# A change to a kernel

A Trainium2 kernel in raw Bass. Each change is traced through the code before it is run; then its result is given, and at the end why.

## The inputs

From the reference program:

~~~python
kernel_name = 'mk_adj_resnorm_d2_adj_256_531f40'
~~~

The reference program's inputs, by name, type and shape:

~~~text
x: float32 [8, 2048, 256]
adj: int32 [8, 2048, 2048]
L0_gnn_W: float32 [512, 256]
L0_gnn_b: float32 [256]
L1_gnn_W: float32 [256, 256]
L1_gnn_a1: float32 [32]
L1_gnn_a2: float32 [32]
L1_gnn_edge_emb: float32 [50, 8]
L1_gnn_ln_gamma: float32 [256]
L1_gnn_ln_beta: float32 [256]
~~~

## The kernel

This version passes the check below. Parts that the changes do not touch are left out, as marked.

~~~python
import numpy as np
import concourse.bass as bass
from concourse import mybir
from contextlib import ExitStack
F32 = mybir.dt.float32
BF16 = mybir.dt.bfloat16
I32 = mybir.dt.int32
ALU = mybir.AluOpType
ACT = mybir.ActivationFunctionType
AX = mybir.AxisListType.X
P = 128
B, N, C = 8, 2048, 256
H, DH = 8, 32
T = N // P
TILES = B * T
TOP = 25
WORDS = 32
PART = T // 2
LISTED = [24, 8]
DCODE = 32
CH = N // 8
CAND = 8 * 8
GROUP = 4
GN = GROUP * P
GROUPS = TILES // GROUP
PAYS = 2 * GROUP
PLACE = C
XROW = C + 1
OWN = XROW + CAND
DEG = OWN + 1
ROW = C + H
SENT = DEG + 1
MARK = 4096.0
FIRST = 143 * P - 1
FAR = -1.0e30
LOWEST = -3.0e38
EPS = 1e-5
SLOTS = [24, 13, 12, 11, 10, 10, 9, 9, 8, 8, 7, 7, 6, 6, 5, 4]
WIDEST = max(SLOTS)
FULL = 16
TOPS = 32
PACKED = P // TOPS
GATHERS = [FULL + (SLOTS[0] - FULL) // PACKED] + SLOTS[1:]
PAIRS = [(1, 2), (5, 7)]
HALF = P // 2
LATER = T + 7
AHEAD = T + 7
IDX_LEAD = (4, 2)
LAG0 = 9
LAG1 = 5
ROUNDS = TILES + LATER + 4
FLAGS_AT = TILES + 2
LAST = TILES - T
RING = 61
# ... lines 55 to 57 left out
CONSTS = 48
ORDER1 = [6, 14, 11, 0, 2, 4, 13, 15, 1, 3, 5, 8, 10, 7, 9, 12]
def tile0(i):
    return i // T, i % T
def tile1(j):
    b, w = j // T, j % T
    return b, (w if b == B - 1 else ORDER1[w])
def ranked_in(r):
    n = r + AHEAD
    return n // GROUP if 0 <= n < TILES and n % GROUP == GROUP - 1 else None
def in_step(k):
    g, m = k // GROUP, k % GROUP
    if g == GROUP - 1:
        return T
    return GROUP * g + GROUP + m // 2
def out_ready(b):
    return b * T + T - 1 + LATER + 4 + 3
# ... lines 75 to 89 left out
PERMS, PERMS_OF_STEP, PERMS_OF = order_perms()
PERM_AT = {x: k for k, x in enumerate(PERMS)}
ROUND_OF = {PERMS[k]: r for r in range(ROUNDS) for k in PERMS_OF[r]}
def fins_in(r):
    return [k // GROUP for k in range(0, (B - 1) * T, GROUP) if ROUND_OF["out", k] == r + 1]
def place_tiles():
    at, order = 0, []
    where, before = {}, {}
# ... lines 98 to 113 left out
RING_AT, RING_FREE = place_tiles()
def pair_of(layer, i):
    u = (tile1(i) if layer else tile0(i))[1]
    for c, pair in enumerate(PAIRS):
        if u in pair:
            there = [k for k in range(i - i % T, i) if (tile1(k) if layer else tile0(k))[1] in pair]
            return c, pair.index(u), bool(there)
    return None
def gathers(layer, i):
    pair = pair_of(layer, i)
    return GATHERS[(tile1(i) if layer else tile0(i))[1]] - (1 if pair and pair[2] else 0)
def gathered(layer, i):
    return 16 * sum(gathers(layer, k) for k in range(i % 4, i + 1, 4))
def pair_before(layer, i):
    return max((k for k in range(i) if pair_of(layer, k) and pair_of(layer, k)[2]), default=None)
def build(nc, x, adj, w0, b0, w1, a1, a2, emb, gamma, beta, out):
    ctx = ExitStack()
    with ctx:
        def sb(name, shape, dt=F32):
            return ctx.enter_context(nc.sbuf_tensor(name, shape, dt))
        def pb(name, shape):
            return ctx.enter_context(nc.psum_tensor(name, shape, F32))
        def sem(name):
            return ctx.enter_context(nc.semaphore(name))
        sorted_d = [nc.dram_tensor(f"sorted_d{b}", (N, SENT), F32).ap() for b in range(B)]
        nat_d = [nc.dram_tensor(f"nat_d{b}", (N, XROW), F32).ap() for b in range(B)]
        table_d = [nc.dram_tensor(f"table_d{b}", (N, ROW), F32).ap() for b in range(B)]
        fin_d = [nc.dram_tensor(f"fin_d{b}", (N, C), F32).ap() for b in range(B - 1)]
        x_rows = x.rearrange("b n c -> (b n) c")
        adj_rows = adj.rearrange("b n m -> (b n) m")
        out_rows = out.rearrange("b n c -> (b n) c")
        adj_i = [sb(f"adj_i{q}", [P, N], I32) for q in range(2)]
        adj_h = [sb(f"adj_h{q}", [P, N], BF16) for q in range(2)]
        lst = sb("lst", [P, PART * LISTED[0]])
# ... lines 148 to 153 left out
        pay = sb("pay", [P, PAYS * SENT])
        pick = [sb(f"pick{q}", [P, GN]) for q in range(2)]
        srt = [sb(f"srt{q}", [P, SENT]) for q in range(2)]
        rank_i = sb("rank_i", [P, T], I32)
        own_first = sb("own_first", [P, T * (SENT - OWN)])
        own_in = sb("own_in", [P, TILES])
        fin = sb("fin", [P, GROUP * C])
        turned_out = [sb(f"turned_out{q}", [P, C]) for q in range(2)]
        idx_raw = sb("idx_raw", [P, PART * (SENT - XROW)])
        idx = [sb(f"idx{q}", [P, PART * sum(LISTED)], I32) for q in range(3)]
        top = [sb(f"top{q}", [P, 2], I32) for q in range(3)]
        pair_i = [sb(f"pair_i{q}", [P, len(PAIRS)], I32) for q in range(3)]
        pair_s = [sb(f"pair_s{layer}", [P, ROW]) for layer in range(2)]
        own_out = sb("own_out", [P, T], I32)
        bad = sb("bad", [P, 3 * T])
        bad_t = sb("bad_t", [P, 1])
        flag_in = sb("flag_in", [P, B])
        flag_i = sb("flag_i", [1, B + 1], I32)
        degf = [sb(f"degf{q}", [P, T]) for q in range(3)]
        has = sb("has", [P, 6])
        ring = sb("ring", [P, RING * ROW])
        xs = [sb(f"xs{q}", [P, C]) for q in range(4)]
        agg = [sb(f"agg{q}", [P, C]) for q in range(2)]
# ... lines 177 to 190 left out
        z2 = sb("z2", [P, C])
        neg = sb("neg", [P, C])
        y2 = sb("y2", [P, C])
        res = [sb(f"res{q}", [P, C]) for q in range(4)]
        stats = sb("stats", [P, 18])
        mv = sb("mv", [P, 6])
        var = sb("var", [P, 3])
        std = sb("std", [P, 3])
        rstd = sb("rstd", [P, 3])
        w0_s = sb("w0_s", [P, 4, C])
        w1_s = sb("w1_s", [P, 2, ROW + H])
        b0_s = sb("b0_s", [1, C])
        emb_s = sb("emb_s", [P, H])
        a1_s = sb("a1_s", [P, DH])
        a2_s = sb("a2_s", [P, DH])
        gam = sb("gam", [P, C])
        bet = sb("bet", [P, C])
        ident = sb("ident", [P, P])
        ones = sb("ones", [P, P])
        ones_h = sb("ones_h", [P, P], BF16)
        below_h = sb("below_h", [P, P], BF16)
        c_i = sb("c_i", [P, 2 * DCODE + PAYS + 1 + B], I32)
        drev = sb("drev", [P, DCODE])
        kno = sb("kno", [P, DCODE])
        count = sb("count", [P, GN])
        quad_i = sb("quad_i", [P, 1], I32)
        quad = sb("quad", [P, 1])
        slots_c = sb("slots_c", [P, T])
        least_c = sb("least_c", [P, T])
        graph_base = sb("graph_base", [P, B])
        cols_i = ring[:, 0:N].bitcast(I32)
        lead_i = ring[0:64, N:N + N // 8].bitcast(I32)
        parts_h = ring[0:64, 2 * N:2 * N + N // 2].bitcast(BF16)
        mark_h = ring[:, 3 * N:3 * N + P // 2].bitcast(BF16)
        cols_h = x1k[:, 0:N // 2]
        count_i = ring[:, 4 * N:4 * N + GN].bitcast(I32)
        pay3 = pay[:, :].rearrange("p (t k) -> p t k", k=SENT)
        g_heat = ring[:, 0:N]
        g_mask = pay[:, 0:N]
        g_rows = ring[:, N:N + TOP * C]
        g_tab = ring[:, N + TOP * C:N + TOP * C + T * ROW]
        g_x1 = x1k[:, 0:T * C]
        g_value = x1k[:, T * C:T * C + N]
        g_heat_t = adj_i[1][:, :].bitcast(F32)
        g_top = sb("g_top", [P, WORDS])
        g_fill = sb("g_fill", [P, WORDS])
        g_idx = sb("g_idx", [P, WORDS], I32)
        g_deg = sb("g_deg", [P, T])
        g_lone = sb("g_lone", [P, 2])
        g_self = sb("g_self", [P, T * H])
        g_sums = sb("g_sums", [P, H])
        g_peak = sb("g_peak", [P, 1])
        score_p = [pb(f"score_p{h}", [P, N // 2]) for h in range(2)]
        turn_p = pb("turn_p", [P, 2 * C])
        lin_p = pb("lin_p", [P, 2 * C])
        code_p = score_p[0][:, :].bitcast(BF16)
        perm_p = score_p[1][:, 0:2 * C]
        pr = score_p[1][:, 2 * C:2 * C + WIDEST * H]
        wh_p = pb("wh_p", [P, 2 * C])
        att_p = pb("att_p", [P, 2 * C])
        x1_p = att_p[:, C:2 * C]
        score_banks = [score_p[0][:, 0:512], score_p[0][:, 512:1024], score_p[1][:, 512:1024],
                       lin_p[:, :], wh_p[:, :], att_p[:, :]]
        BANKS = len(score_banks)
        def score(n, c):
            return score_banks[(4 * n + c) % BANKS]
        weights_ld = sem("weights_ld")
        consts_done = sem("consts_done")
        parts_ready = sem("parts_ready")
        weights_done = sem("weights_done")
        adj_ld = [sem(f"adj_ld{q}") for q in range(2)]
        cast_done = sem("cast_done")
        cast_used = sem("cast_used")
        score_ready = sem("score_ready")
        score_used = sem("score_used")
        onehot_ready = sem("onehot_ready")
        tot_ready = sem("tot_ready")
        tot_copied = sem("tot_copied")
        rank_ready = sem("rank_ready")
        rank_used = sem("rank_used")
        place_put = sem("place_put")
        nat_st = [sem(f"nat_st{q}") for q in range(2)]
        pay_ld = [sem(f"pay_ld{q}") for q in range(2)]
        pick_ready = sem("pick_ready")
        permuted = sem("permuted")
        perm_copied = sem("perm_copied")
# ... lines 277 to 350 left out
        def need(eng, s, value):
            if value > 0:
                eng.wait_ge(s, value)
        def take(eng, s, count=1):
            eng.wait_ge(s, count)
            eng.sem_clear(s)
        def ring_tile(layer, i):
            u = (tile1(i) if layer else tile0(i))[1]
            width = ROW if layer else XROW
            at = RING_AT[layer, i] * ROW
            return ring[:, at:at + SLOTS[u] * width]
        def x1_at(i):
            return x1k[:, i % X1_KEPT * C:(i % X1_KEPT + 1) * C]
        def idx_word(u, word):
            part = u // PART
            return part * PART * LISTED[0] + u % PART * LISTED[part] + word
        def idx_at(b, u, word):
            if u == 0 and FULL <= word < GATHERS[0]:
                return top[b % 3][:, word - FULL:word - FULL + 1]
            at = idx_word(u, word)
            return idx[b % 3][:, at:at + 1]
        def idx_part(b, part):
            wide = LISTED[part]
            at = idx_word(part * PART, 0)
            return idx[b % 3][:, at:at + PART * wide].rearrange("p (u k) -> p u k", k=wide)
        def rank_at(g):
            return turn_p[:, 0:P] if GROUP * g + GROUP - 1 < AHEAD else lin_p[:, C:C + P]
        def first(i):
            return 0 <= i < TILES
        def pay_used(eng, g):
            if 0 <= g < GROUP:
                eng.wait_ge(scattered[g % 2], 16 * GROUP * (g // 2 + 1))
            elif g >= GROUP:
                eng.wait_ge(permuted, PERM_AT["in", GROUP * g + GROUP - 1] + 1)
# ... lines 385 to 400 left out
        def _(sp):
            def load_adj(k):
                q = k % 2
                need(sp, cast_done, k - 1)
                sp.dma_start(adj_i[q][:, :], adj_rows[k * P:(k + 1) * P, :]).then_inc(adj_ld[q], 16)
            def store_table(i):
                b, u = tile0(i)
                sp.wait_ge(tab_ready, i + 1)
                sp.dma_start(table_d[b][u * P:(u + 1) * P, :], tab[i % 4][:, :]).then_inc(tab_st[i % 4], 16)
            def store_perm(x):
                kind, k = PERMS[x]
                sp.wait_ge(perm_copied, x + 1)
                if kind == "in":
                    b, g, m = k // T, k // GROUP % GROUP, k % GROUP
                    rows = sorted_d[b].rearrange("(m p g) c -> g m p c", p=P, g=GROUP)
                    sp.dma_start(rows[g, m], srt[k % 2][:, :]).then_inc(srt_out[k % 2], 16)
                else:
                    sp.dma_start(out_rows[k * P:(k + 1) * P, :], turned_out[k % 2][:, :]).then_inc(out_st[k % 2], 16)
            def store_final(j):
                b, u = tile1(j)
                sp.wait_ge(final_ready, j + 1)
                sp.dma_start(fin_d[b][u * P:(u + 1) * P, :], res[j % 4][:, :]).then_inc(final_out[j % 4], 16)
            def load_fin(k):
                b, g = k // GROUP, k % GROUP
                for q in range(4):
                    sp.wait_ge(final_out[q], 16 * (T // 4) * (b + 1))
                if k:
                    sp.wait_ge(permuted, PERM_AT["out", GROUP * k - 1] + 1)
                sp.dma_start(fin[:, :].rearrange("p (m c) -> p m c", c=C),
                             fin_d[b].rearrange("(m p g) c -> g p m c", p=P, g=GROUP)[g]).then_inc(fin_ld, 16)
            def load_idx(b, part):
                for q in range(2):
                    if b:
                        sp.wait_ge(srt_out[q], 16 * (T // 2) * b)
                    else:
                        sp.wait_ge(scattered[q], 16 * GROUP * (GROUP // 2))
                need(sp, idx_ready, 2 * b + part)
                sp.dma_start(idx_raw[:, :].rearrange("p (u k) -> p u k", k=SENT - XROW),
                             sorted_d[b][part * PART * P:(part + 1) * PART * P, XROW:SENT]
                             .rearrange("(u p) k -> p u k", p=P)).then_inc(idx_ld, 16)
            def load_pay(g):
                pay_used(sp, g - 2)
                if g >= 2:
                    sp.wait_ge(nat_st[g % 2], 16 * (g // 2))
                sp.dma_start(pay3[:, GROUP * (g % 2):GROUP * (g % 2 + 1), 0:C],
                             x_rows[g * GN:(g + 1) * GN, :].rearrange("(t p) c -> p t c", p=P)).then_inc(pay_ld[g % 2], 16)
            def store_places(g):
                b, at = g // GROUP, g % GROUP * GN
                sp.wait_ge(pay_ld[g % 2], 16 * (g // 2 + 1))
                sp.wait_ge(place_put, g + 1)
                sp.dma_start(nat_d[b][at:at + GN, :].rearrange("(t p) c -> p t c", p=P),
                             pay3[:, GROUP * (g % 2):GROUP * (g % 2 + 1), 0:XROW]).then_inc(nat_st[g % 2], 16)
            def load_self(i):
                need(sp, z_ready, i - 3)
                b, u = tile0(i)
                sp.dma_start(xs[i % 4][:, :], sorted_d[b][u * P:(u + 1) * P, 0:C]).then_inc(xs_ld[i % 4], 16)
# ... lines 457 to 460 left out
            sp.dma_start(b0_s[:, :], b0.rearrange("(a n) -> a n", a=1)).then_inc(weights_ld, 16)
            sp.dma_start(a1_s[:, :], a1.rearrange("(a n) -> a n", a=1).broadcast_to([P, DH])).then_inc(weights_ld, 16)
            sp.dma_start(a2_s[:, :], a2.rearrange("(a n) -> a n", a=1).broadcast_to([P, DH])).then_inc(weights_ld, 16)
            sp.dma_start(gam[:, :], gamma.rearrange("(a n) -> a n", a=1).broadcast_to([P, C])).then_inc(weights_ld, 16)
            sp.dma_start(bet[:, :], beta.rearrange("(a n) -> a n", a=1).broadcast_to([P, C])).then_inc(weights_ld, 16)
            sp.dma_start(emb_s[:, :], emb[1:2, :].broadcast_to([P, H])).then_inc(weights_ld, 16)
            load_adj(2)
            load_pay(0)
# ... lines 469 to 485 left out
            for r in range(ROUNDS):
# ... lines 487 to 500 left out
                if n % GROUP == 2 and n // GROUP + 1 < GROUPS:
                    load_pay(n // GROUP + 1)
                for part in range(2):
                    b, u = (r + IDX_LEAD[part] + 1) // T, (r + IDX_LEAD[part] + 1) % T
                    if u == 0 and 1 <= b < B:
                        load_idx(b, part)
                for k in fins_in(r):
                    load_fin(k)
# ... lines 509 to 532 left out
        def _(pool):
            steps = 0
            def step(last):
                nonlocal steps
                steps += 1
                last.then_inc(consts_done, 1)
                pool.wait_ge(consts_done, steps)
            step(pool.memset(mark_h, 0.0))
            step(pool.memset(ones_h[:, :], 1.0))
            step(pool.affine_select(out=mark_h, in_=mark_h, compare_op=ALU.not_equal,
                                    fill=MARK, base=0, pattern=[[-1, P]], channel_multiplier=1))
            step(pool.iota(lead_i[0:1, :], pattern=[[-8, N // 8]], base=N, channel_multiplier=0))
            step(pool.iota(lead_i[32:33, 0:8], pattern=[[-1, 8]], base=0, channel_multiplier=0))
            assert steps == CONSTS0
            step(pool.memset(ident[:, :], 0.0))
            step(pool.memset(ones[:, :], 1.0))
            for u in range(T):
                step(pool.memset(slots_c[:, u:u + 1], float(SLOTS[u] if u else FULL)))
            step(pool.memset(slots_c[0:TOPS, 0:1], float(SLOTS[0])))
            for u in sum(PAIRS, ()):
                step(pool.memset(slots_c[HALF:P, u:u + 1], float(SLOTS[u] - 1)))
            step(pool.memset(least_c[:, :], 0.5))
            step(pool.memset(least_c[:, T - 1:T], -1.0))
            step(pool.memset(below_h[:, :], 1.0))
            step(pool.iota(c_i[:, 0:DCODE], pattern=[[-1, DCODE]], base=DCODE - 1, channel_multiplier=0))
            step(pool.iota(c_i[:, DCODE:2 * DCODE], pattern=[[1, DCODE]], base=0, channel_multiplier=0))
            step(pool.iota(c_i[:, 2 * DCODE:2 * DCODE + PAYS], pattern=[[0, 2], [P, GROUP]], base=0,
                           channel_multiplier=1))
            step(pool.iota(c_i[:, 2 * DCODE + PAYS:2 * DCODE + PAYS + 1], pattern=[[0, 1]], base=0,
                           channel_multiplier=1))
            step(pool.iota(c_i[:, 2 * DCODE + PAYS + 1:2 * DCODE + PAYS + 1 + B], pattern=[[N, B]], base=0,
                           channel_multiplier=0))
            step(pool.iota(count_i, pattern=[[1, GN]], base=0, channel_multiplier=0))
            step(pool.affine_select(out=ident[:, :], in_=ident[:, :], compare_op=ALU.not_equal,
                                    fill=1.0, base=0, pattern=[[-1, P]], channel_multiplier=1))
            step(pool.tensor_copy(drev[:, :], c_i[:, 0:DCODE]))
            step(pool.tensor_copy(kno[:, :], c_i[:, DCODE:2 * DCODE]))
            step(pool.memset(kno[:, 0:1], -1.0))
            step(pool.tensor_copy(pay3[:, :, OWN], c_i[:, 2 * DCODE:2 * DCODE + PAYS]))
            step(pool.tensor_copy(graph_base[:, :], c_i[:, 2 * DCODE + PAYS + 1:2 * DCODE + PAYS + 1 + B]))
            step(pool.tensor_copy(count[:, :], count_i))
            step(pool.affine_select(out=below_h[:, :], in_=below_h[:, :], compare_op=ALU.is_gt,
                                    fill=0.0, base=0, pattern=[[1, P]], channel_multiplier=-1))
            assert steps == CONSTS1
            step(pool.iota(cols_i, pattern=[[-1, N]], base=FIRST, channel_multiplier=0))
            step(pool.tensor_scalar(cols_i, cols_i, 65536.0, None, ALU.mult))
            step(pool.tensor_copy(cols_h.bitcast(BF16), ring[:, 0:N]))
            assert steps == CONSTS
            def gather(layer, i):
                b, u = tile1(i) if layer else tile0(i)
                width = ROW if layer else XROW
                source = table_d[b] if layer else nat_d[b]
                need(pool, agg_ready, RING_FREE[layer, i][0])
                need(pool, att_ready, RING_FREE[layer, i][1])
                to = ring_tile(layer, i)
                if layer == 0:
                    if u % PART == 0:
                        pool.wait_ge(idx_ready, 2 * b + u // PART + 1)
                    if u == 0:
                        for q in range(2):
                            pool.wait_ge(nat_st[q], 16 * (GROUP // 2) * (b + 1))
                elif i % T == 0:
                    pool.wait_ge(idx_local, b + 1)
                    for q in range(4):
                        pool.wait_ge(tab_st[q], 16 * (T // 4) * (b + 1))
# ... lines 598 to 612 left out
            def scatter_out(j):
                b, u = tile1(j)
                pool.wait_ge(final_ready, j + 1)
                pool.indirect_dma_start(
                    out=out_rows, out_offset=bass.IndirectOffsetOnAxis(ap=own_out[:, u:u + 1], axis=0),
                    in_=res[j % 4][:, :], in_offset=None, bounds_check=None).then_inc(last_out[j % 4], 16)
            def scatter_rows(g):
                pool.wait_ge(rank_put, g + 1)
                pool.wait_ge(pay_ld[g % 2], 16 * (g // 2 + 1))
                for t in range(GROUP):
                    pool.indirect_dma_start(
                        out=sorted_d[0], out_offset=bass.IndirectOffsetOnAxis(
                            ap=rank_i[:, GROUP * g + t:GROUP * g + t + 1], axis=0),
                        in_=pay3[:, GROUP * (g % 2) + t, :], in_offset=None,
                        bounds_check=None).then_inc(scattered[g % 2], 16)
# ... lines 628 to 639 left out
            def body(b):
                take(pool, g_go)
                pool.iota(adj_i[1][:, :], pattern=[[-1, N]], base=int(MARK) + N, channel_multiplier=0)
                pool.drain()
                pool.tensor_copy(g_value, adj_i[1][:, :])
# ... lines 645 to 659 left out
            def cast(n):
                act.wait_ge(adj_ld[n % 2], 16 * (n // 2 + 1))
                if n < T + 2:
                    need(act, score_ready, 4 * (n - 1))
                else:
                    need(act, cast_used, n - 1 - T)
                pay_used(act, n // GROUP - 2)
                act.activation(adj_h[n % 2][:, :], adj_i[n % 2][:, :], ACT.Copy,
                               accum_out=pay3[:, n % PAYS, DEG:DEG + 1]).then_inc(cast_done, 1)
            def totals(g):
                act.wait_ge(tot_ready, g + 1)
                act.activation(tot_s[:, :], rank_at(g)[:, 0:1], ACT.Copy).then_inc(tot_copied, 1)
            def copy_perm(x):
                kind, k = PERMS[x]
                act.wait_ge(permuted, x + 1)
                if kind == "in":
                    need(act, srt_out[k % 2], 16 * ((k - T) // 2))
                    act.activation(own_in[:, k:k + 1], perm_p[:, OWN:OWN + 1], ACT.Copy)
                    act.activation(srt[k % 2][:, :], perm_p[:, 0:SENT], ACT.Copy).then_inc(perm_copied, 1)
                else:
                    need(act, out_st[k % 2], 16 * (k // 2))
                    act.activation(turned_out[k % 2][:, :], perm_p[:, 0:C], ACT.Copy).then_inc(perm_copied, 1)
            def turn(i):
                act.wait_ge(turned, i + 1)
                need(act, lin_ready, i - 1)
                act.activation(h_t[i % 2][:, 0:C], turn_p[:, 0:C], ACT.Copy)
                act.activation(h_t[i % 2][:, C:2 * C], turn_p[:, C:2 * C], ACT.Relu).then_inc(h_ready, 1)
            def turn_x1(i):
                b, u = tile0(i)
                act.wait_ge(x1_turned, i + 1)
                need(act, wh_ready, i - 1)
                for c in range(2):
                    last = act.activation(x1_t[i % 2][:, P * c:P * (c + 1)], x1_p[:, P * c:P * (c + 1)], ACT.Copy,
                                          accum_out=xsum[b % 2][:, c * T + u:c * T + u + 1])
                last.then_inc(x1t_ready, 1)
            def table(i):
                b, u = tile0(i)
                act.wait_ge(wh_ready, i + 1)
                need(act, tab_st[i % 4], 16 * (i // 4))
                act.activation(tab[i % 4][:, :], wh_p[:, 0:ROW], ACT.Copy)
                act.activation(self_s[b % 3][:, u * H:(u + 1) * H], wh_p[:, ROW:ROW + H], ACT.Copy)\
                    .then_inc(tab_ready, 1)
            def mean(b):
                act.wait_ge(mean_summed, b + 1)
                act.activation(mean_wh[:, :], turn_p[:, 0:C], ACT.Copy, scale=1.0 / N)\
                    .then_inc(mean_ready, 1)
            def copy_att(j):
                act.wait_ge(att_ready, j + 1)
                act.activation(att_s[j % 2][:, :], att_p[:, 0:C], ACT.Copy).then_inc(att_copied, 1)
            def exps(j):
                w = SLOTS[tile1(j)[1]] * H
                act.wait_ge(logits_ready, j + 1)
                act.activation(pr[:, 0:w], e[:, 0:w], ACT.Exp).then_inc(exp_ready, 1)
            def elu(j):
                act.wait_ge(z2_ready, j + 1)
                act.activation(neg[:, :], z2[:, :], ACT.Relu, scale=-1.0)
                act.drain()
                act.activation(neg[:, :], neg[:, :], ACT.Exp, scale=-1.0).then_inc(elu_ready, 1)
            def roots(r):
                act.wait_ge(var_ready, r + 1)
                act.activation(std[:, :], var[:, :], ACT.Sqrt).then_inc(std_ready, 1)
# ... lines 721 to 797 left out
        def _(pe):
            def mark(n):
                pe.wait_ge(cast_done, n + 1)
                for c in range(4):
                    at = slice(512 * c, 512 * (c + 1))
                    need(pe, score_used, 4 * n + c - BANKS + 1)
                    pe.matmul(score(n, c), mark_h, adj_h[n % 2][:, at], start=True, stop=False)
                    pe.matmul(score(n, c), ones_h[0:64, :], parts_h[:, at], start=False, stop=True)\
                        .then_inc(score_ready, 1)
            def ranks(g):
                pe.wait_ge(onehot_ready, g + 1)
                pe.matmul(rank_at(g)[:, 0:1], onehot[:, :], ones_h[:, 0:1], start=True, stop=True).then_inc(tot_ready, 1)
                pe.wait_ge(tot_copied, g + 1)
                pe.matmul(rank_at(g), tot_s[:, 0:1].broadcast_to([P, P]), below_h[:, :], start=True, stop=False)
                pe.matmul(rank_at(g), below_h[:, :], onehot[:, :], start=False, stop=True).then_inc(rank_ready, 1)
            def permute(x):
                kind, k = PERMS[x]
                pe.wait_ge(pick_ready, x + 1)
                need(pe, perm_copied, x)
                if kind == "in":
# ... lines 818 to 828 left out
            def turn(i):
                pe.wait_ge(agg_ready, i + 1)
                pe.wait_ge(xs_ld[i % 4], 16 * (i // 4 + 1))
                need(pe, h_ready, i)
                for c in range(2):
                    pe.transpose(turn_p[:, P * c:P * (c + 1)], xs[i % 4][:, P * c:P * (c + 1)], ident[:, :])
                for c in range(2):
                    last = pe.transpose(turn_p[:, P * (c + 2):P * (c + 3)],
                                        agg[i % 2][:, P * c:P * (c + 1)], ident[:, :])
                last.then_inc(turned, 1)
            def linear(i):
                pe.wait_ge(h_ready, i + 1)
                need(pe, z_ready, i)
                if ranked_in(i) is not None:
                    pe.wait_ge(rank_used, ranked_in(i) + 1)
                pe.matmul(lin_p[:, 0:C], ones[0:1, :], b0_s[0:1, :], start=True, stop=False)
                for c in range(4):
                    last = pe.matmul(lin_p[:, 0:C], h_t[i % 2][:, P * c:P * (c + 1)], w0_s[:, c, :],
                                     start=False, stop=(c == 3))
                last.then_inc(lin_ready, 1)
            def turn_x1(i):
                pe.wait_ge(x1_ready, i + 1)
                need(pe, x1t_ready, i)
                for c in range(2):
                    last = pe.transpose(x1_p[:, P * c:P * (c + 1)],
                                        x1_at(i)[:, P * c:P * (c + 1)], ident[:, :])
                last.then_inc(x1_turned, 1)
            def heads(i):
                pe.wait_ge(x1t_ready, i + 1)
                need(pe, tab_ready, i)
                for c in range(2):
                    last = pe.matmul(wh_p[:, 0:ROW + H], x1_t[i % 2][:, P * c:P * (c + 1)], w1_s[:, c, :],
                                     start=(c == 0), stop=(c == 1))
                last.then_inc(wh_ready, 1)
            def mean(b):
                pe.wait_ge(xsum_ready, b + 1)
                for c in range(2):
                    last = pe.matmul(turn_p[:, 0:C], xmean[:, c:c + 1].broadcast_to([P, P]), w1_s[:, c, 0:C],
                                     start=(c == 0), stop=(c == 1))
                last.then_inc(mean_summed, 1)
# ... lines 869 to 927 left out
            def body(b):
# ... lines 929 to 956 left out
                with pe.Fori(0, T) as t:
                    for h in range(H):
                        take(pe, g_head)
                        for c in range(T):
                            last = pe.matmul(
                                score_p[c // 8][:, P * (c % 8):P * (c % 8 + 1)],
                                g_tab[:, c * ROW + C + h:c * ROW + C + h + 1].broadcast_to([P, P]),
                                ident[:, :], start=True, stop=True)
                        last.then_inc(g_row, 1)
# ... lines 966 to 979 left out
        def _(dve):
            v = nc.vector
            def settle():
                v.drain()
            def normal(dst, src, j):
                return v.tensor_scalar(dst, src, mv[:, 2 * j:2 * j + 1], rstd[:, j:j + 1],
                                       ALU.subtract, ALU.mult)
            def score_weights():
                dve.wait_ge(weights_ld, 16 * 8)
                settle()
                for a_s, to in ((a2_s, C), (a1_s, ROW)):
                    for c in range(2):
                        prod = rprod[:, C * c:C * (c + 1)].rearrange("p (h d) -> p h d", d=DH)
                        v.tensor_tensor(prod, w1_s[:, c, 0:C].rearrange("p (h d) -> p h d", d=DH),
                                        a_s[:, :].unsqueeze(1).broadcast_to([P, H, DH]), ALU.mult)
                    settle()
                    for c in range(2):
# ... lines 997 to 1000 left out
            def top_lists(src, put, rounds):
                for r in range(rounds):
                    v.max(put(r), src)
                    settle()
                    if r < rounds - 1:
                        v.match_replace(src, put(r), src, 0.0)
                        settle()
            def mark(n):
                dve.wait_ge(cast_done, n + 1)
                v.tensor_tensor(adj_h[n % 2][:, :], adj_h[n % 2][:, :], code_p, ALU.mult)
            def best(n, c):
                return pay3[:, n % PAYS, XROW + 8 * c:XROW + 8 * c + 8]
            def free_pay(n):
                if n % GROUP == 0:
                    pay_used(dve, n // GROUP - 2)
            def chunks(n):
                free_pay(n)
                for c in range(8):
                    last = v.max(best(n, c), adj_h[n % 2][:, CH * c:CH * (c + 1)])
                last.then_inc(cast_used, 1)
            def search(n):
                mark(n)
                settle()
                chunks(n)
            def search_first(n):
                free_pay(n)
                for c in range(4):
                    dve.wait_ge(score_ready, 4 * n + c + 1)
                    v.max(best(n, 2 * c), score(n, c)[:, 0:CH])
                    v.max(best(n, 2 * c + 1), score(n, c)[:, CH:2 * CH]).then_inc(score_used, 1)
            def degree_codes(g):
                settle()
                dve.wait_ge(cast_done, GROUP * g + GROUP)
                counts = pay3[:, GROUP * (g % 2):GROUP * (g % 2 + 1), DEG]
                v.tensor_scalar(degc[:, :], counts, float(DCODE - 1), None, ALU.min)
                settle()
                v.tensor_tensor(onehot[:, :].rearrange("p (d t) -> p d t", t=GROUP),
                                degc[:, :].unsqueeze(1).broadcast_to([P, DCODE, GROUP]),
                                drev[:, :].unsqueeze(2).broadcast_to([P, DCODE, GROUP]), ALU.is_equal)\
                    .then_inc(onehot_ready, 1)
            def rank_rows(g):
# ... lines 1042 to 1044 left out
                settle()
                mine = rank[:, GROUP * g:GROUP * (g + 1)]
                v.tensor_reduce(mine, rprod[:, 0:P].rearrange("p (d t) -> p t d", t=GROUP), AX, ALU.add)
                settle()
                need(dve, nat_st[g % 2], 16 * (g // 2))
                v.tensor_scalar(pay3[:, GROUP * (g % 2):GROUP * (g % 2 + 1), PLACE], mine, float(GROUP),
                                float(g % GROUP), ALU.mult, ALU.add).then_inc(place_put, 1)
                if g < GROUP:
                    v.tensor_scalar(rank_i[:, GROUP * g:GROUP * (g + 1)], mine, float(GROUP), float(g),
                                    ALU.mult, ALU.add).then_inc(rank_put, 1)
            def pick_rows(x):
                kind, k = PERMS[x]
                need(dve, permuted, x - 1)
                there = pick[x % 2][:, :].rearrange("p (t c) -> p t c", c=P)
                if kind == "in":
                    g, part = k // GROUP, k % GROUP
                    mine = rank[:, GROUP * g:GROUP * (g + 1)]
                else:
                    g, part = k // GROUP, k % GROUP
                    if g < GROUP:
                        dve.wait_ge(own_ld, 16)
                        own = own_first[:, :].rearrange("p (k c) -> p k c", c=SENT - OWN)[:, :, 0]
                    else:
                        dve.wait_ge(perm_copied, PERM_AT["in", GROUP * g + GROUP - 1] + 1)
                        own = own_in
                    mine = own[:, GROUP * g:GROUP * (g + 1)]
                v.tensor_tensor(there, mine.unsqueeze(2).broadcast_to([P, GROUP, P]),
                                count[:, P * part:P * (part + 1)].unsqueeze(1).broadcast_to([P, GROUP, P]),
                                ALU.is_equal).then_inc(pick_ready, 1)
            def index_rows(b, part):
                q = b % 3
                at = part * PART
                wide = LISTED[part]
                raw = idx_raw[:, :].rearrange("p (u k) -> p u k", k=SENT - XROW)
                l3 = lst[:, 0:PART * wide].rearrange("p (u k) -> p u k", k=wide)
                f3 = rprod[:, 0:PART * wide].rearrange("p (u k) -> p u k", k=wide)
                b3 = rprod[:, 0:PART * wide].bitcast(I32).rearrange("p (u k) -> p u k", k=wide)
                i3 = idx_part(b, part)
                none = 0.0 if b else MARK
                rounds = [-(-SLOTS[at + u] // 8) for u in range(PART)]
                settle()
                dve.wait_ge(idx_ld, 16 * (2 * b + part + 1))
                for x in range(max(rounds)):
                    for u in range(PART):
                        if x < rounds[u]:
                            v.max(l3[:, u, 8 * x:8 * x + 8], raw[:, u, 0:CAND])
                        elif x < wide // 8:
                            v.memset(l3[:, u, 8 * x:8 * x + 8], 0.0)
                    settle()
                    again = [u for u in range(PART) if x + 1 < rounds[u]]
                    for u in again:
                        v.match_replace(raw[:, u, 0:CAND], l3[:, u, 8 * x:8 * x + 8], raw[:, u, 0:CAND], 0.0)
                    if again:
                        settle()
                v.tensor_scalar(f3, l3, none, None, ALU.is_gt)
                v.tensor_copy(degf[q][:, at:at + PART], raw[:, :, DEG - XROW])
                if b == B - 1:
                    v.tensor_scalar(own_out[:, at:at + PART], raw[:, :, OWN - XROW], quad[:, 0:1], float(b * N),
                                    ALU.add, ALU.add)
                settle()
                v.tensor_reduce(found[:, at:at + PART], f3, AX, ALU.add)
                settle()
                v.tensor_tensor(bad[:, 2 * T + at:2 * T + at + PART], found[:, at:at + PART],
                                degf[q][:, at:at + PART], ALU.is_lt)
                v.scalar_tensor_tensor(f3, l3, none, l3[:, :, 0:1].broadcast_to([P, PART, wide]),
                                       ALU.is_le, ALU.mult)
                settle()
                if b == 0:
                    v.scalar_tensor_tensor(l3, l3, none, l3, ALU.is_gt, ALU.mult)
                    settle()
                v.tensor_tensor(f3, l3, f3, ALU.add)
                settle()
                if b == 0:
                    v.tensor_scalar(l3, f3, -1.0, MARK + N, ALU.mult, ALU.add)
                else:
                    v.tensor_scalar(l3, b3, -1.0 / 65536, float(FIRST), ALU.mult, ALU.add)
                settle()
                v.tensor_scalar(i3, l3, float(N - 1), None, ALU.min)
                settle()
                if part == 0:
                    for z in range(PACKED):
                        word = idx_word(0, FULL + 2 * z)
                        v.tensor_copy(top[q][TOPS * z:TOPS * (z + 1), :], idx[q][0:TOPS, word:word + 2])
                    for c, pair in enumerate(PAIRS):
                        for z, u in enumerate(pair):
                            word = idx_word(u, SLOTS[u] - 1)
                            v.tensor_copy(pair_i[q][HALF * z:HALF * (z + 1), c:c + 1], idx[q][0:HALF, word:word + 1])
                v.drain().then_inc(idx_ready, 1)
            def index_places(i, rows):
                b, u = tile0(i)
                q, pair = b % 3, pair_of(0, i)
                places = rows.rearrange("p (k c) -> p c k", c=XROW)[:, PLACE, :]
                n = FULL if u == 0 else SLOTS[u] - 1 if pair else SLOTS[u]
                last = v.tensor_copy(idx_part(b, u // PART)[:, u % PART, 0:n], places[:, 0:n])
                if u == 0:
                    v.tensor_copy(top[q][:, :], places[:, FULL:FULL + 2])
                if pair and not pair[2]:
                    v.tensor_copy(pair_i[q][:, pair[0]:pair[0] + 1], pair_s[0][:, PLACE:PLACE + 1])
                if u == T - 1:
                    last.then_inc(idx_local, 1)
            def check_graph(b):
                q = b % 3
                v.tensor_tensor(bad[:, 0:T], degf[q][:, :], slots_c[:, :], ALU.is_gt)
                v.tensor_tensor(bad[:, T:2 * T], degf[q][:, :], least_c[:, :], ALU.is_lt)
                v.tensor_scalar(has[:, 2 * q:2 * q + 1], degf[q][:, T - 1:T], 0.5, None, ALU.is_gt)
                v.tensor_scalar(has[:, 2 * q + 1:2 * q + 2], degf[q][:, T - 1:T], 0.5, None, ALU.is_lt)
                settle()
                v.tensor_reduce(flag_in[:, b:b + 1], bad[:, :], AX, ALU.max)
                settle()
            def unpack(rows, width):
                for q in range(1, PACKED):
                    v.tensor_copy(rows[0:TOPS, (FULL + 2 * q) * width:(FULL + 2 * q + 2) * width],
                                  rows[TOPS * q:TOPS * (q + 1), FULL * width:(FULL + 2) * width])
            def unpair(layer, i, rows, width):
                u, s = (tile1(i) if layer else tile0(i))[1], pair_of(layer, i)[1]
                last = slice((SLOTS[u] - 1) * width, SLOTS[u] * width)
                v.tensor_copy(rows[0:HALF, last], pair_s[layer][HALF * s:HALF * (s + 1), 0:width])
                v.tensor_copy(rows[HALF:P, last], rows[HALF:P, 0:width])
# ... lines 1163 to 1186 left out
            def graph_terms(b):
                q = b % 3
                settle()
                dve.wait_ge(tab_ready, T * (b + 1))
                v.tensor_reduce(xmean[:, :], xsum[b % 2][:, :].rearrange("p (c t) -> p c t", t=T), AX, ALU.add)\
                    .then_inc(xsum_ready, 1)
                s3 = self_s[q][:, :].rearrange("p (u h) -> p u h", h=H)
                v.tensor_tensor(s3, s3, emb_s[:, :].unsqueeze(1).broadcast_to([P, T, H]), ALU.add)
                v.tensor_tensor(val[b % 2][:, :].rearrange("p (u k) -> p u k", k=WIDEST),
                                degf[q][:, :].unsqueeze(2).broadcast_to([P, T, WIDEST]),
                                kno[:, 0:WIDEST].unsqueeze(1).broadcast_to([P, T, WIDEST]), ALU.is_gt)
                settle()
            def steps(r):
# ... lines 1200 to 1234 left out
                if first(j):
                    dve.wait_ge(rows_ld[1][j % 4], gathered(1, j))
                    own = self_s[b % 3][:, u * H:(u + 1) * H]
                    if u == 0:
                        unpack(ring_tile(1, j), ROW)
                        settle()
                        v.tensor_tensor(e3[0:TOPS, FULL:, :], g3[0:TOPS, FULL:, C:ROW], own[0:TOPS, :]
                                        .unsqueeze(1).broadcast_to([TOPS, k - FULL, H]), ALU.add)
                    if pair_of(1, j):
                        unpair(1, j, ring_tile(1, j), ROW)
                        settle()
                    w = k if u else FULL
                    v.tensor_tensor(e3[:, 0:w, :], g3[:, 0:w, C:ROW],
                                    own.unsqueeze(1).broadcast_to([P, w, H]), ALU.add)
                    settle()
                    v.scalar_tensor_tensor(ev, ev, 0.2, ev, ALU.mult, ALU.max)
                    settle()
                    v.tensor_reduce(mx[:, :], e3.rearrange("p k h -> p h k"), AX, ALU.max)
                    settle()
                    v.tensor_tensor(e3, e3, mx[:, :].unsqueeze(1).broadcast_to([P, k, H]), ALU.subtract)\
                        .then_inc(logits_ready, 1)
                if first(j2):
# ... lines 1257 to 1273 left out
                if first(i2):
                    dve.wait_ge(lin_ready, i2 + 1)
                    v.scalar_tensor_tensor(z0[:, :], lin_p[:, 0:C], 0.0, xs[i2 % 4][:, :],
                                           ALU.max, ALU.add).then_inc(z_ready, 1)
                if first(j2):
# ... lines 1279 to 1289 left out
                settle()
                for x, there in enumerate((i2, j2, j3)):
                    if first(there):
                        v.bn_aggr(mv[:, 2 * x:2 * x + 2], stats[:, 6 * x:6 * x + 6])
                if first(j):
                    p3 = pr[:, 0:k * H].rearrange("p (k h) -> p k h", h=H)
                    g4 = g3[:, :, 0:C].rearrange("p k (h d) -> p k h d", d=DH)
                    dve.wait_ge(exp_ready, j + 1)
                    v.tensor_tensor(p3, p3, val[b % 2][:, u * WIDEST:u * WIDEST + k].unsqueeze(2)
                                    .broadcast_to([P, k, H]), ALU.mult)
                settle()
                v.tensor_scalar(var[:, :], mv[:, :].rearrange("p (j k) -> p j k", k=2)[:, :, 1], EPS, None, ALU.add)\
                    .then_inc(var_ready, 1)
                if first(j):
# ... lines 1304 to 1306 left out
                    settle()
                    v.tensor_tensor(p3, p3, su[:, :].unsqueeze(1).broadcast_to([P, k, H]), ALU.mult)
                    settle()
                    w = k if u else FULL
                    if u == 0:
                        v.tensor_tensor(g4[0:TOPS, FULL:], g4[0:TOPS, FULL:], p3[0:TOPS, FULL:, :].unsqueeze(3)
                                        .broadcast_to([TOPS, k - FULL, H, DH]), ALU.mult)
                        settle()
                    v.tensor_tensor(g4[:, 0:w], g4[:, 0:w], p3[:, 0:w, :].unsqueeze(3)
                                    .broadcast_to([P, w, H, DH]), ALU.mult).then_inc(weighted, 1)
            v.memset(parts_h, 0.0)
            settle()
            dve.wait_ge(consts_done, CONSTS0)
            v.tensor_copy(parts_h[0:1, :].rearrange("p (q k) -> p q k", k=8),
                          lead_i[0:1, :].unsqueeze(2).broadcast_to([1, N // 8, 8]))
            v.tensor_copy(parts_h[32:33, :].rearrange("p (q k) -> p q k", k=8),
                          lead_i[32:33, 0:8].unsqueeze(1).broadcast_to([1, N // 8, 8]))
            v.drain().then_inc(parts_ready, 1)
            v.memset(mv[:, :], 1.0)
            v.memset(e[:, FULL * H:], FAR)
            for n in range(AHEAD):
                if n == T:
                    settle()
                    dve.wait_ge(consts_done, CONSTS)
                    v.tensor_copy(score_p[0][:, :], cols_h)
                    settle()
                for x in PERMS_OF_STEP[n]:
                    pick_rows(x)
                if n == GROUP - 1:
                    dve.wait_ge(consts_done, CONSTS1)
                    v.tensor_scalar(quad_i[:, :], c_i[:, 2 * DCODE + PAYS:2 * DCODE + PAYS + 1], GROUP - 1, None,
                                    ALU.bitwise_and)
                    settle()
                    v.tensor_scalar(quad[:, :], quad_i[:, :], float(GN), None, ALU.mult)
                if n % GROUP == GROUP - 1:
                    degree_codes(n // GROUP)
                if n < T:
                    search_first(n)
                else:
                    search(n)
                if n % GROUP == GROUP - 1:
                    rank_rows(n // GROUP)
                if n in (T + 1, T + 2):
                    index_rows(0, n - T - 1)
                if n == T + 2:
                    score_weights()
            mark(AHEAD)
            settle()
            for r in range(ROUNDS):
                j, n = r - LATER, r + AHEAD
# ... lines 1357 to 1361 left out
                steps(r)
                for part in range(2):
                    b = (r + IDX_LEAD[part]) // T
                    if (r + IDX_LEAD[part]) % T == 0 and 1 <= b < B:
                        index_rows(b, part)
                if r == FLAGS_AT:
                    v.drain().then_inc(flag_put, 1)
# ... lines 1369 to 1375 left out
            def layernorm(src):
                v.bn_stats(stats[:, 0:6], src)
                settle()
                v.bn_aggr(mv[:, 0:2], stats[:, 0:6])
                settle()
                v.tensor_scalar(var[:, 0:1], mv[:, 1:2], EPS, None, ALU.add)
                v.drain().then_inc(g_var, 1)
                take(dve, g_std)
                v.reciprocal(rstd[:, 0:1], std[:, 0:1])
                settle()
            def body(b):
                take(dve, g_value_ready)
                with dve.Fori(0, T) as t:
# ... lines 1389 to 1396 left out
                    v.scalar_tensor_tensor(g_fill[:, :], g_top[:, :], MARK,
                                           g_top[:, 0:1].broadcast_to([P, WORDS]), ALU.is_le, ALU.mult)
                    settle()
                    v.scalar_tensor_tensor(g_top[:, :], g_top[:, :], MARK, g_top[:, :], ALU.is_gt, ALU.mult)
                    settle()
                    v.tensor_tensor(g_top[:, :], g_top[:, :], g_fill[:, :], ALU.add)
                    v.tensor_scalar(g_lone[:, 0:1], g_deg[:, bass.ds(t, 1)], 0.5, None, ALU.is_gt)
                    v.tensor_scalar(g_lone[:, 1:2], g_deg[:, bass.ds(t, 1)], float(TOP), LOWEST,
                                    ALU.is_gt, ALU.mult)
                    settle()
                    v.tensor_scalar(g_top[:, :], g_top[:, :], -1.0, MARK + N, ALU.mult, ALU.add)
                    settle()
                    v.tensor_scalar(g_top[:, :], g_top[:, :], float(N - 1), None, ALU.min)
                    settle()
                    v.tensor_scalar(g_idx[:, :], g_top[:, :], graph_base[:, bass.ds(b, 1)], None, ALU.add)
# ... lines 1412 to 1418 left out
                    take(dve, g_lin)
                    v.scalar_tensor_tensor(z0[:, :], lin_p[:, 0:C], 0.0, xs[0][:, :], ALU.max, ALU.add)
                    settle()
                    layernorm(z0[:, :])
# ... lines 1423 to 1431 left out
                with dve.Fori(0, T) as t:
                    take(dve, g_adj)
                    v.tensor_scalar(g_mask, adj_i[0][:, :], -FAR, FAR, ALU.mult, ALU.add)
                    with dve.Fori(0, H) as h:
                        v.drain().then_inc(g_head, 1)
                        take(dve, g_row)
                        for g in range(2):
                            v.tensor_scalar(g_heat[:, 1024 * g:1024 * (g + 1)], score_p[g][:, :],
                                            g_self[:, bass.ds(t * H + h, 1)], None, ALU.add)
                        settle()
# ... lines 1442 to 1477 left out
_INS = ["x", "adj", "L0_gnn_W", "L0_gnn_b", "L1_gnn_W", "L1_gnn_a1", "L1_gnn_a2",
        "L1_gnn_edge_emb", "L1_gnn_ln_gamma", "L1_gnn_ln_beta"]
def kernel(**inputs):
# ... lines 1481 to 1486 left out
    for name in _INS:
        a = _np.ascontiguousarray(inputs[name])
        arrays[f"in_{name}_dram"] = a
        args.append(nc.dram_tensor(f"in_{name}_dram", a.shape, _mybir.dt.from_np(a.dtype),
                                   kind="ExternalInput").ap())
    out = nc.dram_tensor("out_dram", (B, N, C), _mybir.dt.float32, kind="ExternalOutput").ap()
# ... lines 1493 to 1496 left out
~~~

## The check

Each version is built for the chip and then run in the instruction-level simulator with its race detector on. The run must end, and the outputs must be finite and agree with the reference within bounds. A version can fail by a data race, a semaphore race, a deadlock, NaN or inf, wrong values, a read of memory that it has not written, or a refusal by the build. The simulator fills memory that was never written with NaN and refuses most reads of bytes that still belong to an earlier tile. The race detector takes semaphore waits and drains, with what follows from them, as order. Queue order serves between TensorE's matmuls and transposes, except in the row-tile case below; on another engine it does not order a compute instruction's write after an earlier compute instruction's read, whatever the distance. It also counts as data races, when nothing orders them, two engines on one PSUM bank and 32-partition quadrant, reads included; two matmuls from different row tiles of one tiling mode into one bank and quadrant; and two Pool instructions in which different Q7 cores both read or both write the same 16 partitions, the cores being counted from each operand's start partition. A wait on an engine's compute instruction covers its earlier compute instructions. Most reads of SBUF or PSUM bytes last written under another tensor's name are refused, padding included.

## Change 1, to the kernel above

~~~diff
--- before.py
+++ after.py
@@ -212,7 +212,6 @@
         c_i = sb("c_i", [P, 2 * DCODE + PAYS + 1 + B], I32)
         drev = sb("drev", [P, DCODE])
         kno = sb("kno", [P, DCODE])
-        count = sb("count", [P, GN])
         quad_i = sb("quad_i", [P, 1], I32)
         quad = sb("quad", [P, 1])
         slots_c = sb("slots_c", [P, T])
@@ -223,7 +222,8 @@
         parts_h = ring[0:64, 2 * N:2 * N + N // 2].bitcast(BF16)
         mark_h = ring[:, 3 * N:3 * N + P // 2].bitcast(BF16)
         cols_h = x1k[:, 0:N // 2]
-        count_i = ring[:, 4 * N:4 * N + GN].bitcast(I32)
+        count_i = ring[:, 4 * N:4 * N + P].bitcast(I32)
+        count_f = ring[:, 4 * N + P:4 * N + 2 * P]
         pay3 = pay[:, :].rearrange("p (t k) -> p t k", k=SENT)
         g_heat = ring[:, 0:N]
         g_mask = pay[:, 0:N]
@@ -247,6 +247,7 @@
         perm_p = score_p[1][:, 0:2 * C]
         pr = score_p[1][:, 2 * C:2 * C + WIDEST * H]
         wh_p = pb("wh_p", [P, 2 * C])
+        count = lin_p[:, C + P:C + 2 * P]
         att_p = pb("att_p", [P, 2 * C])
         x1_p = att_p[:, C:2 * C]
         score_banks = [score_p[0][:, 0:512], score_p[0][:, 512:1024], score_p[1][:, 512:1024],
@@ -562,7 +563,7 @@
                            channel_multiplier=1))
             step(pool.iota(c_i[:, 2 * DCODE + PAYS + 1:2 * DCODE + PAYS + 1 + B], pattern=[[N, B]], base=0,
                            channel_multiplier=0))
-            step(pool.iota(count_i, pattern=[[1, GN]], base=0, channel_multiplier=0))
+            step(pool.iota(count_i, pattern=[[1, P]], base=0, channel_multiplier=0))
             step(pool.affine_select(out=ident[:, :], in_=ident[:, :], compare_op=ALU.not_equal,
                                     fill=1.0, base=0, pattern=[[-1, P]], channel_multiplier=1))
             step(pool.tensor_copy(drev[:, :], c_i[:, 0:DCODE]))
@@ -570,7 +571,7 @@
             step(pool.memset(kno[:, 0:1], -1.0))
             step(pool.tensor_copy(pay3[:, :, OWN], c_i[:, 2 * DCODE:2 * DCODE + PAYS]))
             step(pool.tensor_copy(graph_base[:, :], c_i[:, 2 * DCODE + PAYS + 1:2 * DCODE + PAYS + 1 + B]))
-            step(pool.tensor_copy(count[:, :], count_i))
+            step(pool.tensor_copy(count_f, count_i))
             step(pool.affine_select(out=below_h[:, :], in_=below_h[:, :], compare_op=ALU.is_gt,
                                     fill=0.0, base=0, pattern=[[1, P]], channel_multiplier=-1))
             assert steps == CONSTS1
@@ -1068,9 +1069,9 @@
                         dve.wait_ge(perm_copied, PERM_AT["in", GROUP * g + GROUP - 1] + 1)
                         own = own_in
                     mine = own[:, GROUP * g:GROUP * (g + 1)]
-                v.tensor_tensor(there, mine.unsqueeze(2).broadcast_to([P, GROUP, P]),
-                                count[:, P * part:P * (part + 1)].unsqueeze(1).broadcast_to([P, GROUP, P]),
-                                ALU.is_equal).then_inc(pick_ready, 1)
+                v.scalar_tensor_tensor(there, count.unsqueeze(1).broadcast_to([P, GROUP, P]), float(P * part),
+                                       mine.unsqueeze(2).broadcast_to([P, GROUP, P]),
+                                       ALU.add, ALU.is_equal).then_inc(pick_ready, 1)
             def index_rows(b, part):
                 q = b % 3
                 at = part * PART
@@ -1329,6 +1330,7 @@
                     settle()
                     dve.wait_ge(consts_done, CONSTS)
                     v.tensor_copy(score_p[0][:, :], cols_h)
+                    v.tensor_copy(count, count_f)
                     settle()
                 for x in PERMS_OF_STEP[n]:
                     pick_rows(x)
~~~

### Trace

1. Hunks in order.
 - The SBUF tensor `count` [P, 512] is removed.
 - `count_i` shrinks to `ring[:, 4 * N:4 * N + P]`, and `count_f` is `ring[:, 4 * N + P:4 * N + 2 * P]`.
 - `count` becomes `lin_p[:, C + P:C + 2 * P]`, which is PSUM.
 - The Pool iota runs over P values instead of GN.
 - The Pool copy writes `count_f`.
 - `pick_rows` uses `scalar_tensor_tensor`: add `float(P * part)`, then `is_equal`.
 - At `n == T` VectorE copies `count_f` into `count`.
 - No semaphore, increment or wait is added.

2. Setup bytes in `ring`. With N = 2048 and P = 128, `count_i` is columns 8192:8320 and `count_f` is 8320:8448. `ring` has 61 * 264 = 16104 columns. `cols_i` ends at 2048, `lead_i` at 2304, `parts_h` at 5120 and `mark_h` at 6208, so nothing overlaps. The number of Pool steps is unchanged, so the `assert steps == CONSTS1` and `CONSTS` lines still hold. Each step waits on its own increment, so the iota finishes before the Pool copy reads it.

3. Can a gather overwrite `count_f` before VectorE has read it? VectorE reads it at n = 16, after `dve.wait_ge(consts_done, CONSTS)`. The first gather in layer 0 waits `idx_ready` at 1. That increment comes from `v.drain().then_inc(idx_ready, 1)` in `index_rows(0, 0)`, at n = 17. The drain follows the copy in VectorE's stream, so `count_f` is read in time.

4. Arithmetic and operand legality. For part = 0, `count + 0` gives 0..127; for part = 3, `count + 384` gives 384..511. These are the values of the old slices, exact in fp32. `mine` is `rank`, `own_first` or `own_in`; the two whose declarations are printed are in SBUF. The instruction therefore has one PSUM tensor input, `count`, and its output `pick` is in SBUF. The Trainium skill's PSUM page allows VectorE at most one PSUM tensor input, and 4-byte writes. The copy into `count` is fp32. Both are legal.

5. Do the columns survive in `lin_p`? `linear` writes columns 0:256 and `rank_at` writes 256:384; `count` holds 384:512. A `start=True` matmul clears status bits over the bank, not data, so the values stay. `lin_p[:, :]` is also `score_banks[3]`, used by `mark(n)` with four matmul groups. `search_first` is called only for n < T, and its last call waits for `score_ready` at 4 * 15 + 4 = 64. The copy at n = 16 comes after that, so no score matmul of the first 16 tiles is pending. Values are not lost on the printed lines.

6. Is the copy at n = 16 alone in the bank? Outside `body(b)`, the other PE writers of `lin_p` are `linear`, which needs `agg_ready` from the later rounds, and `ranks(g)` with 4g + 3 >= AHEAD = 23, that is g >= 5. `ranks(5)` needs `onehot_ready` at 6, and `degree_codes(5)` falls at n = 23. Neither can be in flight at n = 16, so the write is quiet. The `settle()` after it drains before any pick.

7. Picks in the prologue. `copy_perm` subtracts T from k, so "in" work appears to start at k = 16. `in_step(16)` is 4 * 4 + 4 = 20. Picks at n = 20 to 22 precede every `agg_ready` and `onehot_ready` 6. They read the bank while PE leaves it alone.

8. Now the main rounds. `lin_p` is [128, 512] fp32, which is exactly 2 KiB: one bank across all four quadrants. Every `pick_rows` now reads that bank. `linear(i)` writes it with five matmuls on PE. Disjoint columns do not help, because the PSUM page counts engines by bank and quadrant. What orders them?

9. Waits before `linear(i)`: `h_ready` i + 1, which follows from `agg_ready` i + 1; `z_ready` i; and `rank_used` only where `ranked_in(i)` is not None. None of these names a pick. On the other side, `pick_rows` waits `permuted` at x - 1 and, for "out" picks, `own_ld` or `perm_copied`. None is `lin_ready`. VectorE's wait for `linear` is `dve.wait_ge(lin_ready, i2 + 1)`, just before `z0`.

10. The existing `rank_used` wait is informative. Rank g is handled in the round r with r + 23 = 4g + 3, and `linear` of that same i = r has to be held off until VectorE has finished reading the other columns of `lin_p`. So without a wait, `linear` can run beside VectorE work. Picks had no such need while `count` lay in SBUF, and the change adds none.

11. A middle trip: group 6 is ranked at n = 27, round 4. `in_step` places k = 24..27 at steps 28, 28, 29, 29, rounds 5 and 6 if step n is round n - 23. In round 5, `linear(4)` may be running once `agg_ready` 5 and `z_ready` 4 are out, until VectorE reaches its `lin_ready` 5 wait. A pick in that window reads the bank under PE's writes.

12. Could the chain through `permuted` and `pick_ready` order them after all? PE's `permute(x)` waits `pick_ready` x + 1, so a `linear` issued after it follows the pick. A pick also follows `permute(x - 2)` and, since PE completes matmuls in order, every earlier `linear`. However, steps 30 and 31 have no "in" permutation. The first pick at step 32 waits only on a permutation from step 29, which says nothing of the `linear` matmuls of the rounds between. Only a `lin_ready` wait already passed by VectorE could cover those, and it covers index i2 rather than the newest i if i2 lags.

13. The main-loop call of `pick_rows`, `order_perms` and the definition of i2 in `steps` are left out. The bodies shown give no direct edge between a pick and the adjacent `linear`. `layer 0` runs for 128 tiles with "in" picks spread through most of them, so safety would require every unseen placement to fall in a quiet window.

14. The rank path is a second exposure. ScalarE's `totals(g)` reads `rank_at(g)` in the same bank for g >= 5, between `onehot_ready` and `rank_ready`, and PE writes there too. A pick placed between `degree_codes` and `rank_rows` would collide; its placement is unseen. `drain` on VectorE does not order PE or ScalarE.

15. Weighing. Initialization, values, operands and names close cleanly. The weak place is the new VectorE read of `lin_p` in `pick_rows` against PE's `linear`, with `ranks` and `totals` behind it. The diff moves a shared read into a busy bank and adds no semaphore. The forecast is a data race by PSUM bank conflict, with some doubt left by the unseen round order.

Verdict before the run: it fails with a data race (chance of passing: 21 in 100).

### Result

The version failed with a data race.

~~~text
PsumBankConflict: PSUM bank conflict (core 0): PE WRITE(lin_p) and the earlier DVE READ(lin_p) both use PSUM bank 5, partitions 0-31, and nothing orders them: the earlier instruction is DVE instruction #353 and engine PE is only synchronized with DVE instructions through #352.
Prior Instruction I-21649 : DVE TensorScalarPtr wait:S[permuted]>=4 out=[dt.float32@pick1_set:[[512, 128], [1, 512]]] in=[dt.float32@lin_p_set+384:[[512, 128], [0, 4], [1, 128]], 128, dt.float32@rank_set+20:[[128, 128], [1, 4], [0, 128]]] op0=AluOpType.add reverse0=False op1=AluOpType.is_equal reverse1=False apply_transpose=False is_tensor_scalar_addr=False is_scalar_tensor_tensor=True is_tensor_tensor_scan=False negate_second_output=False  update:S[pick_ready]++1
Current Instruction I-14446 :  PE Matmult wait:S[rank_used]>=6 out=[dt.float32@lin_p_set:[[512, 128], [1, 256]]] in=[dt.float32@b0_s_set:[[256, 1], [1, 256]], dt.float32@ones_set:[[128, 1], [1, 128]]] start_tensor_calc=True stop_tensor_calc=False tile_size=(32, 128) tile_position=(0, 0) 
~~~

## Trying a fix

Steps 8 and 9 found this. The pick with `permuted` at 4 reads `lin_p` column 384; PE's bias matmul in `linear(0)`, behind `rank_used` 6, writes columns 0:256, synchronized only through DVE #352. Keeping the 128-column `count` in SBUF removes the bank sharing for every pick.

~~~diff
--- before.py
+++ after.py
@@ -224,5 +224,5 @@
         cols_h = x1k[:, 0:N // 2]
         count_i = ring[:, 4 * N:4 * N + P].bitcast(I32)
-        count_f = ring[:, 4 * N + P:4 * N + 2 * P]
+        count = sb("count", [P, P])[:, :]
         pay3 = pay[:, :].rearrange("p (t k) -> p t k", k=SENT)
         g_heat = ring[:, 0:N]
@@ -248,5 +248,4 @@
         pr = score_p[1][:, 2 * C:2 * C + WIDEST * H]
         wh_p = pb("wh_p", [P, 2 * C])
-        count = lin_p[:, C + P:C + 2 * P]
         att_p = pb("att_p", [P, 2 * C])
         x1_p = att_p[:, C:2 * C]
@@ -572,5 +571,5 @@
             step(pool.tensor_copy(pay3[:, :, OWN], c_i[:, 2 * DCODE:2 * DCODE + PAYS]))
             step(pool.tensor_copy(graph_base[:, :], c_i[:, 2 * DCODE + PAYS + 1:2 * DCODE + PAYS + 1 + B]))
-            step(pool.tensor_copy(count_f, count_i))
+            step(pool.tensor_copy(count, count_i))
             step(pool.affine_select(out=below_h[:, :], in_=below_h[:, :], compare_op=ALU.is_gt,
                                     fill=0.0, base=0, pattern=[[1, P]], channel_multiplier=-1))
@@ -1331,5 +1330,4 @@
                     dve.wait_ge(consts_done, CONSTS)
                     v.tensor_copy(score_p[0][:, :], cols_h)
-                    v.tensor_copy(count, count_f)
                     settle()
                 for x in PERMS_OF_STEP[n]:
~~~

Picks no longer touch PSUM, so neither `linear`, `ranks` nor `totals` can collide with them. VectorE already waits `consts_done` at CONSTS1 at n = 3, which covers the Pool copy, and no step count changes. SBUF still holds 384 fewer columns than the original `count`, and the narrow iota and the added offset remain. The small remaining risk is the `scalar_tensor_tensor` form, whose arithmetic is exact and whose operands all start at partition 0. Chance of passing: 95 in 100.

The patched version passed the check.

The run confirms that with `count` in SBUF the reported conflict is gone and no other fault shows; the patched version was not run on a chip. The patch cures the fault by taking `count` out of `lin_p`, and adds no wait. It gives up the PSUM placement, so `count` again takes 128 SBUF columns instead of none, against 512 originally. The narrow iota and the added offset stay. No other printed place needs mending.

## Why change 1 failed

The deciding rule comes from the Trainium skill's PSUM page and from the check: two engines on one PSUM bank and 32-partition quadrant need an order between them, whatever columns they touch and even where one only reads. Before the change `count` was an SBUF tensor, so a pick did not touch the bank at all. By the PSUM page, an overlap on a chip raises `PSUM_COLLISION`, and the colliding read mostly returns wrong data, so a chip is exposed too.

The trace in hindsight. Steps 8 and 9 decided it, and both hold. Step 11's trip used k = 24 to 27 with `linear(4)` in round 5; the reported pair is k = 21 with `linear(0)`, one rank group earlier, where `need` skips the `z_ready` wait that holds `linear(4)`. Steps 10 to 14 rested partly on the left-out lines of `steps`, `order_perms`, `rank_rows` and the main loop; the message settles that doubt for this pair. Step 12 goes too far in saying that only a `lin_ready` wait could cover the `linear` matmuls before a pick: a VectorE wait on any later PE compute instruction, such as the last matmul of `ranks`, covers them too. The reported pair is the other way round, with the pick first and `linear(0)` after it. The second exposure, in step 14, `totals` reading `rank_at(g)` against a pick, was not reported as a separate fault.

To carry over. When a constant moves from SBUF into spare columns of a PSUM bank, treat each of its reads as an access to the whole bank and check that every other engine's use of that bank and quadrant is ordered with it.
